# A change to a kernel

A Trainium2 kernel in raw Bass. Each change is traced through the code before it is run; then its result is given, and at the end why.

## The inputs

From the reference program:

~~~python
kernel_name = 'mk_gnn_preln_d2_gnn_r8_3ab9ff'
~~~

The reference program's inputs, by name, type and shape:

~~~text
x: float32 [12500, 64]
src: int32 [400000]
dst: int32 [400000]
edge_attr_64: float32 [400000, 64]
edge_weight: float32 [400000]
L0_gnn_W: float32 [64, 64]
L0_gnn_b: float32 [64]
L1_gnn_global_attr: float32 [512, 64]
L1_gnn_W1: float32 [192, 64]
L1_gnn_b1: float32 [64]
L1_gnn_W2: float32 [64, 64]
L1_gnn_b2: float32 [64]
L1_gnn_W3: float32 [64, 64]
L1_gnn_b3: float32 [64]
L1_gnn_g1: float32 [64]
L1_gnn_bt1: float32 [64]
L1_gnn_g2: float32 [64]
L1_gnn_bt2: float32 [64]
L1_gnn_g3: float32 [64]
L1_gnn_bt3: float32 [64]
~~~

## The kernel

This version passes the check below. Parts that the changes do not touch are left out, as marked.

~~~python
import concourse.bass as bass
from concourse import mybir
from contextlib import ExitStack
N = 12500
E = 400000
D = 64
P = 128
B = -(-N // P)
LAST = N - (B - 1) * P
NPAD = B * P
W = D + 1
T = 25
TT = E // P
CS = TT // T
ST = 5
KS = T // ST
KB = ST * B
UB = 5
HU = 7
HV = 16
HT = 15
# ... lines 22 to 24 left out
HR = HU * HT
HC = HV * HT
# ... lines 27 to 29 left out
TA = 18
NT = (E - EG) // P
NB = NT // TA
SPAN = 7
KEY = SPAN * B
KH = KEY // 2
RA = TA * SPAN
BI = 5
NI = CS // UB - 2
TB = BI * TA
# ... lines 40 to 66 left out
def gnn_kernel(nc, x, src, dst, ea, ew, w0, b0, gattr, w1, b1, w2, b2, w3, b3, g1, bt1, g2, bt2, g3, bt3, out):
    f32, bf16, f16, i32 = mybir.dt.float32, mybir.dt.bfloat16, mybir.dt.float16, mybir.dt.int32
    ALU, ACT, AX = mybir.AluOpType, mybir.ActivationFunctionType, mybir.AxisListType
# ... lines 70 to 85 left out
    with ctx:
        def sb(name, shape, dt=f32):
            return ctx.enter_context(nc.sbuf_tensor(name, shape, dt))
        def sem(name):
            return ctx.enter_context(nc.semaphore(name))
        VT = sb("VT", [P, (B + 1) * P])
        AT = sb("AT", [P, (B + 1) * P])
        Hs = sb("Hs", [P, B * D])
        S1 = sb("S1", [P, HP // 2 + 1 + UB * T * W])
# ... lines 95 to 101 left out
        EB = HP // 2 + 1
# ... lines 103 to 113 left out
        cmask = AT[0:HR, 12230:12230 + HC]
# ... lines 115 to 132 left out
        sel_u = sb("sel_u", [HR, HU])
        row_u = sb("row_u", [P, 2])
# ... lines 135 to 137 left out
        pick = sb("pick", [HU, HU, 2])
        nrow = sb("nrow", [1, B])
        src_c = sb("src_c", [P, UB, T], i32)
        sidx = sb("sidx", [P, UB, T], i32)
# ... lines 142 to 151 left out
        iota_i = sb("iota_i", [P, P], i32)
        iota_f = sb("iota_f", [P, P])
        iota_b = sb("iota_b", [P, P], bf16)
        mod_i = sb("mod_i", [P, P], i32)
        pid_i = sb("pid_i", [P, 1], i32)
        pid_f = sb("pid_f", [P, 1])
        pmod_i = sb("pmod_i", [P, 1], i32)
        pmod_f = sb("pmod_f", [P, 1])
        ident = sb("ident", [P, P])
        fold = sb("fold", [P, P])
        before = sb("before", [P, P])
        before_h = sb("before_h", [P, P], f16)
        last_row = sb("last_row", [P, P])
        ones = sb("ones", [P, P])
# ... lines 166 to 175 left out
        tmm_i = sb("tmm_i", [NB, 2, TA], i32)
        tmm_f = sb("tmm_f", [NB, 2, TA])
# ... lines 178 to 188 left out
        arow_i = sb("arow_i", [TB, 3, P], i32)
        ahl_i = sb("ahl_i", [TB, 2, P], i32)
        arow = sb("arow", [TB, 5, P])
        aw_b = sb("aw_b", [TB, P], bf16)
        abase_i = sb("abase_i", [TB, 1], i32)
        abase = sb("abase", [TB, 1])
        abatch = sb("abatch", [TB, BI])
        batch_of = sb("batch_of", [TB, BI])
        acol = sb("acol", [P, 2 * TB])
        pj_i = sb("pj_i", [P, 1], i32)
        pj_f = sb("pj_f", [P, 2])
# ... lines 200 to 203 left out
        rown = sb("rown", [P, BI])
        roh = sb("roh", [P, P])
        MT_sb = sb("MT_sb", [P, RA])
        M_sb = sb("M_sb", [P, D])
        tile_of = sb("tile_of", [TB, RA])
        slot_of = sb("slot_of", [P, 1])
# ... lines 210 to 213 left out
        tio_i = S1[0:TB, EB + 1800:EB + 1800 + RA].bitcast(i32)
        slot_i = S1[:, EB + 2000:EB + 2000 + RA].bitcast(i32)
        slot_f = S1[:, EB + 2200:EB + 2200 + RA]
        slot_m = S1[:, EB + 2400:EB + 2400 + RA]
        mod_f = S1[:, EB + 2600:EB + 2600 + P]
        rt_i = S1[:, EB + 2800:EB + 2800 + 2 * HR].rearrange("p (k n) -> p k n", k=2).bitcast(i32)
        rt_f = S1[:, EB + 3050:EB + 3050 + 2 * HR].rearrange("p (k n) -> p k n", k=2)
        ct_i = S1[:, EB + 3300:EB + 3300 + HC].bitcast(i32)
        cmul = VT[0:HR, DB + 1000:DB + 1000 + HC]
# ... lines 223 to 243 left out
        MT_ps = [PS[n * D:(n + 1) * D, 5 * 512:5 * 512 + RA] for n in range(2)]
        MT_all = bank(5, RA)
        small_ps = PS[:, 3 * 512 + 448:3 * 512 + 464]
        M_ps = PS[0:RA, 3 * 512 + 128:3 * 512 + 192]
        aT_ps = bank(6, 5 * TB).rearrange("p (n t) -> p n t", t=TB)
        ab_ps = PS[0:RA, 6 * 512 + 5 * TB:6 * 512 + 5 * TB + BI]
        aw_ps = bank(3, P, D)
        iota_ps = bank(4, P)
        cnt_ps = bank(5, HC, HR)
        cntT_ps = bank(6, HU, HV * ST)
        ex_ps = bank(7, HV * ST, HU)
        tot_ps = PS[0:HU, 7 * 512 + 100:7 * 512 + 101]
        rb_ps = PS[0:HU, 7 * 512 + 102:7 * 512 + 103]
        row_ps = bank(4, (B + 1) * ST, 2)
# ... lines 258 to 272 left out
        s_src = sem("src_loaded")
# ... lines 274 to 277 left out
        s_const = sem("constants_ready")
# ... lines 279 to 297 left out
        s_bp2 = sem("pair_tables_product")
        s_pt = sem("pair_tables_ready")
        s_O = sem("bucket_one_hots_ready")
        s_L = sem("chunk_starts_product")
        s_R = sem("chunk_ends_ready")
# ... lines 303 to 308 stand in the diff
        s_sc = [sem(f"edge_rows_scattered_{q}") for q in range(UB)]
        s_ip = sem("iota_in_psum")
        s_mw = sem("chunk_weighted")
        s_xc = sem("centred")
        s_sq = sem("squared")
# ... lines 314 to 319 left out
        s_Hs = sem("h_table_rows_in_sbuf")
# ... lines 321 to 331 left out
        s_ap = sem("tile_weights_product")
        s_ke = sem("tile_weights_in_sbuf")
# ... lines 334 to 342 left out
        s_wp = sem("chunk_product")
        s_wa = sem("chunk_added")
# ... lines 345 to 348 left out
        s_pa = sem("pair_added")
# ... lines 350 to 359 left out
        s_fok = sem("extra_buffers_free")
# ... lines 361 to 363 left out
        s_fm = sem("extra_product")
# ... lines 365 to 384 left out
        cuts = [2 + (2 * UB - 2) * i // NG for i in range(NG + 1)]
        block = ctx.enter_context(nc.Block())
        @block.sync
        def _(sp):
# ... lines 389 to 396 left out
            def load_batches(g, b, nb):
                sp.wait_ge(s_ak, g)
                for n in range(3):
                    a = tile_v[n][ds(b * TA, nb * TA), :]
                    sp.dma_start(arow_i[0:nb * TA, n, :], a.bitcast(i32) if n == 2 else a).then_inc(s_al, 16)
            def load_chunk(c, q):
                for to, a in zip((gsrc_i, gdst_i, gew), chunk_of):
                    sp.dma_start(to[:, q, 0:TG], a[ds(c * P, P), :]).then_inc(s_gm[q], 16)
            def refill(c, q, rounds):
# ... lines 406 to 411 stand in the diff
            for n, w in enumerate((w0, w1[0:D, :], w1[D:2 * D, :], w2, w3)):
                for o in (0, D):
                    sp.dma_start(Wd[o:o + D, n, o:o + D], w).then_inc(s_w, 16)
            sp.dma_start(Wo[:, D:P], w1[D:2 * D, :]).then_inc(s_w, 16)
# ... lines 416 to 422 left out
            sp.dma_start(brow[:, :], b0.rearrange("(o d) -> o d", o=1).broadcast_to([P, D])).then_inc(s_w, 16)
            load_chunk(0, 0)
            load_chunk(1, 1)
            for n in range(3):
                a = tile_v[n][0:TA, :]
                sp.dma_start(arow_i[0:TA, n, :], a.bitcast(i32) if n == 2 else a).then_inc(s_al, 16)
            sp.wait_ge(s_vb, 1)
            for q in range(UB):
                load_rows(q, q)
            sp.dma_start(dst_all, dst_chunks).then_inc(s_da, 16)
            sp.dma_start(dst_rest, dst_batches).then_inc(s_da, 16)
            hv = h_tab.rearrange("(b p) d -> p b d", p=P)
            for i in range(NG):
                if 0 < i <= UB:
                    refill(UB + i - 1, i - 1, 1)
                sp.wait_ge(s_Hs, i + 2)
                sp.dma_start(hv[:, i * GB:(i + 1) * GB, :],
                             Hs[:, i * GC:(i + 1) * GC].rearrange("p (b d) -> p b d", d=D)).then_inc(s_Ho[i % 2], 16)
                if i == 1:
# ... lines 442 to 446 left out
                    with nc.allow_non_contiguous_dma(reason="one row for all partitions"):
                        sp.dma_start(bases[:, :], base_d.rearrange("(o c) f -> o (c f)", o=1).broadcast_to([P, 2 * RB])).then_inc(s_bl, 16)
            load_batches(1, 1, BI)
            with sp.Fori(0, NI - 1) as i:
                load_batches(i + 2, BI * i + BI + 1, BI)
                for j in range(BI):
                    refill(UB * i + 2 * UB + j, j, i + 2)
            load_batches(NI + 1, NB - BI, BI)
            for j in range(BI):
                refill(UB * NI + UB + j, j, NI + 1)
            sp.wait_ge(s_pt, 1)
            for q in range(UB):
                sp.wait_ge(s_sc[q], 16 * T * (NI + 2))
# ... lines 460 to 465 left out
            def next_chunk(c, q):
                sp.wait_ge(s_wp, c + 1)
# ... lines 468 to 470 left out
            with sp.Fori(0, NL) as i:
# ... lines 472 to 477 left out
            for c in range(2 * NL + 2, CA):
                next_chunk(c, c % 2)
                if c == 2 * NL + 2:
# ... lines 481 to 487 left out
                    with nc.allow_non_contiguous_dma(reason="one row for 64 partitions"):
                        for q in range(2):
                            sp.dma_start(Hs[q * D:(q + 1) * D, :].rearrange("p (j n) -> p j n", n=P),
                                         rec_d.rearrange("o (j q n) -> o q j n", q=2, n=P)[:, q].broadcast_to([D, B // 2, P])).then_inc(s_rl, 16)
            sp.wait_ge(s_zero, 2)
            load_x(X2)
            sp.wait_ge(s_wa, CA + 2)
            extra = sp.value_load(nf_i[0:1, 0:1], min_val=0, max_val=CS)
            with sp.If(extra > 0), sp.Fori(0, extra) as i:
                sp.wait_ge(s_fok, i + 1)
# ... lines 498 to 509 left out
        def _(pool):
            g = nc.gpsimd
            g.iota(iota_i[:, :], pattern=[[1, P]], base=0, channel_multiplier=0)
            g.iota(pid_i[:, :], pattern=[[0, 1]], base=0, channel_multiplier=1)
            g.iota(iotar_i.rearrange("p (b s) -> p b s", s=ST), pattern=[[1, B], [0, ST]], base=0, channel_multiplier=0)
            g.iota(iotak_i, pattern=[[1, KEY]], base=0, channel_multiplier=0)
            g.iota(iotap_i, pattern=[[1, NP]], base=0, channel_multiplier=0)
            g.iota(node_i, pattern=[[1, B]], base=1, channel_multiplier=B)
            g.iota(tio_i.rearrange("p (t d) -> p t d", d=SPAN), pattern=[[1, TA], [0, SPAN]], base=0, channel_multiplier=0)
            g.iota(rt_i[:, 0, :], pattern=[[1, HU], [0, HT]], base=0, channel_multiplier=0)
# ... lines 520 to 530 stand in the diff
            def gather(c, q, rounds):
                pool.wait_ge(s_gm[q], 48 * rounds)
                pool.wait_ge(s_wp, c + 1)
                pool.sem_inc(s_pace, 1)
                for t in range(TG):
# ... lines 536 to 542 stand in the diff
            pool.wait_ge(s_sc[1], 16 * T * (NI + 2))
            pool.wait_ge(s_O, KS * CS + KS)
            pool.wait_ge(s_Ho[0], 16 * 4)
            pool.wait_ge(s_Ho[1], 16 * 3)
            with pool.Fori(0, CA // 2) as i:
# ... lines 548 to 550 left out
            pool.wait_ge(s_wa, CA + 2)
            extra = pool.value_load(nf_i[0:1, 0:1], min_val=0, max_val=CS)
            with pool.If(extra > 0), pool.Fori(0, extra) as i:
                pool.wait_ge(s_fl, 48 * i + 48)
                pool.sem_inc(s_pace, 1)
                for t in range(T):
                    pool.indirect_dma_start(
                        out=xgat[:, t * D:(t + 1) * D], out_offset=None, in_=h_tab,
# ... lines 559 to 565 stand in the diff
            def square(n, xc, sq):
                act.wait_ge(s_xc, n + 1)
                nc.scalar.activation(sq, xc, ACT.Square).then_inc(s_sq, 1)
            def deviation(n, q):
                act.wait_ge(s_var, n + 1)
                nc.scalar.activation(ln_r[:, q, :], ln_v[:, q, :], ACT.Sqrt, bias=eps_t[:, :], scale=1.0 / D).then_inc(s_std, 1)
            def transposed_h(n, hT):
                act.wait_ge(s_hTp, n + 1)
                nc.scalar.copy(hT, T_all).then_inc(s_hTs, 1)
            def next_starts(m):
                act.wait_ge(s_R, m + 1)
# ... lines 577 to 582 stand in the diff
            column(2, 2, 1)
            next_starts(1)
            for q in range(3, UB):
                column(q, q, 1)
            square(0, xc1[:, 0, :], sq1[:, 0, :])
            for i in range(NG):
# ... lines 589 to 595 left out
                if 0 < i <= UB:
                    column(UB + i - 1, i - 1, 2)
            def tile_weights(b, k):
                for h in range(2):
                    act.wait_ge(s_ap, 2 * (TA * b + k) + h + 5)
                    nc.scalar.copy(A_out[:, h * (B // 2):(h + 1) * (B // 2), k * SPAN:(k + 1) * SPAN],
                                   A_ps[(2 * k + h) % 3].rearrange("p (h d) -> p h d", d=SPAN)).then_inc(s_ke, 1)
# ... lines 603 to 605 left out
            def batch_columns(b):
                act.wait_ge(s_Mp, b + 1)
                nc.scalar.copy(M_sb[0:RA, :], M_ps).then_inc(s_Ms, 1)
            def tiles(b, before):
                batch_rows(before)
                for k in range(TA):
                    tile_weights(b, k)
                    if k == 2:
                        batch_columns(before)
            for k in range(TA):
                tile_weights(0, k)
            with act.Fori(0, NI) as i:
                for j in range(BI):
                    column(UB * i + 2 * UB + j, j, i + 3)
                    next_starts(UB * i + 2 * UB + j)
                    tiles(BI * i + j + 1, BI * i + j)
# ... lines 622 to 630 left out
            def pair(p, j, rounds):
# ... lines 632 to 634 left out
                nc.scalar.drain()
                act.wait_ge(s_pa, p)
                for t in range(UT):
                    nc.scalar.activation(poh[:, j % PR, t * P:(t + 1) * P], iota_f[:, :], ACT.Abs,
                                         bias=nprel[:, MADE[j] % 2, t:t + 1])
                nc.scalar.drain()
                nc.scalar.activation(poh[:, j % PR, :], poh[:, j % PR, :], ACT.Relu, bias=ones[:, 0:1],
# ... lines 642 to 647 left out
            with act.Fori(0, NL) as i:
# ... lines 649 to 701 left out
        def _(dve):
            V = nc.vector
            def fence():
                V.drain()
# ... lines 706 to 716 left out
            V.memset(ones[:, :], 1.0)
            V.drain().then_inc(s_zero, 1)
            dve.wait_ge(s_iota, 1)
            V.tensor_copy(iota_f[:, :], iota_i[:, :])
            V.tensor_copy(iota_b[:, :], iota_i[:, :])
# ... lines 722 to 724 left out
            V.tensor_copy(rt_f, rt_i)
            V.memset(hots_u[0][:, :, 0, :], 1.0)
            V.memset(hots_u[1][:, :, 0, :], 1.0)
            V.memset(hi_b[:, TT:HP], -1.0)
            V.memset(v_b[:, TT:HP], -1.0)
# ... lines 730 to 786 stand in the diff
                    up = V.tensor_tensor(rank_ps[(k + 1) % 2], rank_ps[k % 2], O[:, k, :], ALU.add)
                    if k == KS - 1:
                        up.then_inc(s_R, 1)
                    hot = O[:, k, :].rearrange("p (b s) -> p s b", s=ST)
                    ranks_of = rank_ps[k % 2].rearrange("p (b s) -> p s b", s=ST)
                    for s in range(ST):
                        done = V.tensor_tensor_reduce(out=Xr[:, s * B:(s + 1) * B], in0=hot[:, s, :], in1=ranks_of[:, s, :],
                                                      scale=1.0, scalar=0.0, op0=ALU.mult, op1=ALU.add,
                                                      accum_out=at[:, k * ST + s:k * ST + s + 1])
# ... lines 796 to 804 stand in the diff
            V.tensor_scalar(v_i, src_i, 7, HV - 1, ALU.arith_shift_right, ALU.bitwise_and)
            fence()
            V.tensor_copy(v_b[:, 0:TT], v_i)
            V.drain().then_inc(s_vb, 1)
            dve.wait_ge(s_hb, 1)
            for i in range(HS):
# ... lines 811 to 813 left out
                v_g = v_b[:, t0:t1].rearrange("p (g t) -> p g t", t=HT)
                if i >= 2:
                    dve.wait_ge(s_hp, i - 1)
                for u in range(1, HU):
                    V.tensor_scalar(hots_u[i % 2][:, 0:n, u, :], hi_g, HV * u - 0.5, None, ALU.is_ge)
# ... lines 819 to 824 stand in the diff
            fence()
            V.tensor_reduce(csum[:, :].rearrange("p (v s) -> p v s", s=ST),
                            cmul.rearrange("p (v r s) -> p v s r", v=HV, s=ST), AX.X, ALU.add).then_inc(s_cs2, 1)
            dve.wait_ge(s_ct, 1)
            V.tensor_copy(cntT[:, :], cntT_ps).then_inc(s_ctT, 1)
# ... lines 830 to 832 left out
            V.tensor_copy(tot_u[:, 1:2], rb_ps)
            fence()
            V.tensor_scalar(off_u[:, :], ex_ps, tot_u[:, 1:2], None, ALU.add).then_inc(s_ou, 1)
            dve.wait_ge(s_ob, 1)
# ... lines 837 to 843 stand in the diff
            V.tensor_reduce(mm_i[0:CA, 1:2], dst_all, AX.X, ALU.max)
            V.tensor_reduce(tmm_i[:, 0, :], tiles_b, AX.X, ALU.min)
            V.tensor_reduce(tmm_i[:, 1, :], tiles_b, AX.X, ALU.max)
            fence()
            V.tensor_copy(mm_f[0:CA, :], mm_i[0:CA, :])
            V.tensor_copy(tmm_f[:, :, :], tmm_i[:, :, :])
            V.tensor_reduce(bmm_i[:, 0:1], tmm_i[:, 0, :], AX.X, ALU.min)
            V.tensor_reduce(bmm_i[:, 1:2], tmm_i[:, 1, :], AX.X, ALU.max)
            fence()
            V.tensor_copy(bmm_f[:, :], bmm_i[:, :])
            V.tensor_tensor(tmm_f[:, 1, :], tmm_f[:, 1, :], tmm_f[:, 0, :], ALU.subtract)
            V.tensor_copy(base_f[0:CA, 0:1], mm_f[0:CA, 0:1])
            V.tensor_tensor(mm_f[0:CA, 1:2], mm_f[0:CA, 1:2], mm_f[0:CA, 0:1], ALU.subtract)
            fence()
            V.tensor_copy(base_f[0:NB, 1:2], bmm_f[:, 0:1])
            V.tensor_reduce(badf[0:NB, 0:1], tmm_f[:, 1, :], AX.X, ALU.max)
            V.tensor_tensor(badf[0:NB, 1:2], bmm_f[:, 1:2], bmm_f[:, 0:1], ALU.subtract)
            V.tensor_scalar(badf[0:CA, 2:3], mm_f[0:CA, 1:2], float(P) - 0.5, None, ALU.is_gt)
            fence()
            V.tensor_copy(base_w[:, :], base_f[:, :])
            V.tensor_scalar(badf[0:NB, 0:1], badf[0:NB, 0:1], float(SPAN) - 0.5, None, ALU.is_gt)
            V.tensor_scalar(badf[0:NB, 1:2], badf[0:NB, 1:2], float(P) - 0.5, None, ALU.is_gt)
            V.drain().then_inc(s_bs, 1)
            V.tensor_tensor(badf[:, 0:1], badf[:, 0:1], badf[:, 1:2], ALU.add)
            fence()
            V.tensor_tensor(badf[:, 3:4], badf[:, 0:1], badf[:, 2:3], ALU.add)
            V.drain().then_inc(s_nw, 1)
            def mean_and_centre(xg, xc):
                V.tensor_reduce(ln_s[:, :], by_block(xg), AX.X, ALU.add)
                fence()
                V.tensor_scalar(ln_m[:, :], ln_s[:, :], 1.0 / D, None, ALU.mult)
                fence()
                V.tensor_tensor(by_block(xc), by_block(xg), ln_m[:, :].unsqueeze(2).broadcast_to([P, GB, D]),
                                ALU.subtract).then_inc(s_xc, 1)
            def normalise(n, q, xc, sq, hg):
                dve.wait_ge(s_sq, n + 1)
                V.tensor_reduce(ln_v[:, q, :], by_block(sq), AX.X, ALU.add).then_inc(s_var, 1)
                scale(n, q, xc, hg)
            def scale(n, q, xc, hg):
# ... lines 883 to 885 left out
                V.scalar_tensor_tensor(out=by_block(hg), in0=by_block(xc), scalar=0.0,
                                       in1=ln_q[:, :].unsqueeze(2).broadcast_to([P, GB, D]),
                                       op0=ALU.max, op1=ALU.mult).then_inc(s_h, 1)
            def table_rows(i):
                dve.wait_ge(s_Hp, i + 1)
                V.tensor_tensor(by_block(Hs[:, i * GC:(i + 1) * GC]), by_block(V_all),
                                brow[:, :].unsqueeze(1).broadcast_to([P, GB, D]), ALU.add).then_inc(s_Hs, 1)
# ... lines 893 to 895 left out
            for i in range(NG):
                if i + 1 < NG:
                    mean_and_centre(X1[:, (i + 1) * GC:(i + 2) * GC], xc1[:, (i + 1) % 2, :])
                for m in range(cuts[i], cuts[i + 1]):
                    ranks(m, m % UB, m % 2, freed=16 * T if m >= UB else None)
# ... lines 901 to 904 left out
            starts = orow[:, :].rearrange("p (b s) -> p b s", s=ST)[:, :, 0]
            V.tensor_tensor(nrow[:, :], starts[:, 1:B + 1], starts[:, 0:B], ALU.subtract).then_inc(s_nr, 1)
# ... lines 907 to 911 left out
            V.tensor_tensor(stf[:, 1:2], stf[:, 0:1], nbk[:, :], ALU.add)
            V.tensor_scalar(stf[:, 2:3], nbk[:, :], 0.5, None, ALU.is_gt)
            fence()
            V.tensor_scalar(sti[:, 1:2], stf[:, 1:2], 1.0, None, ALU.subtract)
            fence()
            V.tensor_single_scalar(sti[:, 2:3], sti[:, 0:1], UNIT - 1, ALU.bitwise_and)
            V.tensor_single_scalar(sti[:, 1:2], sti[:, 1:2], 10, ALU.arith_shift_right)
            fence()
            V.tensor_single_scalar(sti[:, 0:1], sti[:, 0:1], 10, ALU.arith_shift_right)
# ... lines 921 to 924 left out
            V.tensor_scalar(stf[:, 6:7], stf[:, 4:5], 0.5, None, ALU.is_gt)
            fence()
            V.scalar_tensor_tensor(out=stf[:, 3:4], in0=stf[:, 3:4], scalar=1.0, in1=stf[:, 5:6],
                                   op0=ALU.add, op1=ALU.subtract)
            V.tensor_tensor(stf[:, 6:7], stf[:, 6:7], stf[:, 2:3], ALU.mult)
            fence()
            V.tensor_tensor(stf[:, 3:4], stf[:, 3:4], stf[:, 2:3], ALU.mult)
            V.drain().then_inc(s_cn, 1)
            dve.wait_ge(s_cu, 1)
            V.tensor_copy(stf[:, 4:5], cum_ps)
            V.tensor_tensor(stf[:, 7:8], cum_ps, stf[:, 3:4], ALU.add)
            fence()
            V.tensor_scalar(c1, iotap_f, stf[:, 7:8], None, ALU.is_ge)
            V.tensor_scalar(c2, iotap_f, stf[:, 4:5], stf[:, 6:7], ALU.is_ge, ALU.mult)
            V.drain().then_inc(s_cc, 1)
            dve.wait_ge(s_bp2, 1)
            V.tensor_scalar(bases2[:, :], beta_ps, float(P), 1.0, ALU.mult, ALU.add)
            V.tensor_scalar(beta_i, beta_ps[0:1, :], float(P), None, ALU.mult)
            V.tensor_tensor(iotap_f[32:33, :], iotap_f[32:33, :], dup_ps[32:33, :], ALU.subtract)
            fence()
            V.tensor_scalar(tau_i, iotap_f[32:33, :], float(NU - 1), float(P), ALU.min, ALU.mult)
            V.drain().then_inc(s_pt, 1)
            dve.wait_ge(s_cum, 1)
            V.tensor_scalar(outs[:, :], small_ps[:, 6:7], 0.5, OUTSIDE, ALU.is_gt, ALU.mult)
            V.tensor_scalar(nf_f[:, :], small_ps[0:1, 6:7], 0.5, float(CS), ALU.is_gt, ALU.mult)
            V.tensor_tensor(bias[:, 0:1], small_ps[:, 1:2], vecs[:, 0:1], ALU.add).then_inc(s_b1, 1)
# ... lines 951 to 954 left out
            def keys(g, nt):
                dve.wait_ge(s_al, 48 * g + 48)
                V.tensor_reduce(abase_i[0:nt, :], arow_i[0:nt, 1, :], AX.X, ALU.min)
                V.tensor_single_scalar(ahl_i[0:nt, 0, :], arow_i[0:nt, 0, :], 7, ALU.arith_shift_right)
                V.tensor_single_scalar(ahl_i[0:nt, 1, :], arow_i[0:nt, 0, :], P - 1, ALU.bitwise_and)
# ... lines 960 to 967 left out
                V.tensor_scalar(arow[0:nt, 0, :], arow[0:nt, 0, :], abase[0:nt, :], outs[0:nt, :], ALU.subtract, ALU.add)
                V.tensor_scalar(abatch[0:nt, :], batch_of[0:nt, :], abase[0:nt, :], None, ALU.mult)
                V.tensor_tensor(arow[0:nt, 3, :], w, arow[0:nt, 2, :], ALU.subtract)
                fence()
                V.scalar_tensor_tensor(out=arow[0:nt, 0, :], in0=ahl_i[0:nt, 0, :], scalar=float(SPAN), in1=arow[0:nt, 0, :],
                                       op0=ALU.mult, op1=ALU.add)
# ... lines 974 to 977 left out
                V.tensor_tensor(arow[0:nt, 3, :], arow[0:nt, 3, :], arow[0:nt, 4, :], ALU.subtract).then_inc(s_ak, 1)
            def columns(g, b, nb):
                dve.wait_ge(s_at, g + 1)
                V.tensor_copy(acol[:, :].rearrange("p (n t) -> p n t", t=TB)[:, :, 0:nb * TA], aT_ps[:, 0:2, 0:nb * TA])
                V.tensor_scalar(rown[0:RA, 0:nb], ab_ps[:, 0:nb], slot_of[0:RA, :], None, ALU.add)
                fence()
                V.tensor_tensor(rown[0:RA, 0:nb], rown[0:RA, 0:nb],
                                bases[0:RA, :].rearrange("p (c f) -> p f c", f=2)[:, 1, ds(b, nb)], ALU.subtract)
                fence()
            def add_batch(b):
# ... lines 988 to 990 left out
                V.tensor_tensor(a, a, aw_ps, ALU.add)
            def tiles(b, j, before=None):
                for k in range(TA):
                    t = j * TA + k
                    if before is not None or k:
                        dve.wait_ge(s_ap, 2 * (TA * b + k))
                    V.tensor_scalar(khot[:, k % 3, :], iota_k[:, :], acol[:, t:t + 1], None, ALU.is_equal)
                    V.scalar_tensor_tensor(out=wlo[:, k % 3, :, :], in0=iota_b[:, :].unsqueeze(1).broadcast_to([P, 3, P]),
                                           scalar=acol[:, TB + t:TB + t + 1], in1=aT_ps[:, 2:5, t:t + 1].broadcast_to([P, 3, P]),
                                           op0=ALU.is_equal, op1=ALU.mult).then_inc(s_kh, 1)
                    if k == 9:
                        if before is not None:
                            add_batch(before)
                        V.tensor_scalar(roh[0:RA, :], iota_f[0:RA, :], rown[0:RA, j:j + 1], None, ALU.is_equal).then_inc(s_ro, 1)
            keys(0, TA)
# ... lines 1006 to 1008 left out
            with dve.Fori(0, NI) as i:
                for j in range(BI):
# ... lines 1011 to 1013 left out
                    ranks(UB * i + 2 * UB + j, j, j % 2, freed=16 * T * i + 32 * T)
                    if j == 0:
                        columns(i + 1, b, BI)
# ... lines 1017 to 1020 left out
            V.tensor_copy(iota_ps, iota_i[:, :])
            fence()
            def chunk(c, q, rounds):
# ... lines 1024 to 1026 left out
                V.tensor_scalar(drel[:, 0:TG], drel[:, 0:TG], bases[:, ds(2 * c, 1)], outs[:, :], ALU.subtract, ALU.add)
                fence()
                dve.wait_ge(s_wp, c + 2)
                V.tensor_tensor(S_oh.rearrange("p (t i) -> p t i", i=P),
                                iota_ps.unsqueeze(1).broadcast_to([P, TG, P]),
                                drel[:, 0:TG].unsqueeze(2).broadcast_to([P, TG, P]), ALU.is_equal).then_inc(s_S, 1)
            def add_chunk(c):
                to = dve.value_load(bases_i[0:1, ds(2 * c, 1)], min_val=0, max_val=N - 1)
                dve.wait_ge(s_wp, c + 3)
                a = AT[0:D, ds(to, P)]
                V.tensor_tensor(a, a, win_ps[0][0:D, :], ALU.add)
                fence()
                V.tensor_tensor(a, a, win_ps[0][D:P, :], ALU.add)
                V.drain().then_inc(s_wa, 1)
            def add_chunk_odd(c):
                to = dve.value_load(bases_i[0:1, ds(2 * c, 1)], min_val=0, max_val=N - 1)
                dve.wait_ge(s_wp, c + 3)
                a = AT[0:D, ds(to, P)]
                V.tensor_tensor(a, a, win_ps[1][0:D, :], ALU.add)
                fence()
                V.tensor_tensor(a, a, win_ps[1][D:P, :], ALU.add)
                V.drain().then_inc(s_wa, 1)
            def pair(p, j, rounds):
                q = j % LR
                dve.wait_ge(s_ld[q], 16 * rounds)
                V.tensor_scalar(prel[:, MADE[j] % 2, :], ld[:, q, :, D], bases2[:, ds(p, 1)], None, ALU.subtract)
                fence()
                V.tensor_tensor(poh[:, j % PR, :].rearrange("p (t i) -> p t i", i=P),
                                iota_ps.unsqueeze(1).broadcast_to([P, UT, P]),
                                prel[:, MADE[j] % 2, :].unsqueeze(2).broadcast_to([P, UT, P]), ALU.is_equal).then_inc(s_oh, 1)
            def add_pair(p, j):
# ... lines 1058 to 1060 left out
                V.tensor_tensor(a, a, pair_ps[j % 3], ALU.add)
                V.drain().then_inc(s_pa, 1)
            for q in range(UB):
                dve.wait_ge(s_sc[q], 16 * T * (NI + 2))
# ... lines 1065 to 1068 left out
            with dve.Fori(0, NL) as i:
# ... lines 1070 to 1084 left out
            V.drain().then_inc(s_vt, 1)
            def edge_part(i):
                for h in range(2):
                    dve.wait_ge(s_ep, 2 * i + h + 1)
                    V.tensor_tensor(VT[:, 2 * i * GC + h * H0:2 * i * GC + H0 + h * H1], E_ps[i % 2][h],
                                    Hs[:, i * GC + h * H0:i * GC + H0 + h * H1], ALU.mult).then_inc(s_em, 1)
            for c in range(2 * NL + 1, CA):
                (add_chunk_odd if c % 2 == 0 else add_chunk)(c - 1)
                chunk(c, c % 2, c // 2 + 1)
                if c == 2 * NL + 1:
# ... lines 1095 to 1099 left out
                    V.tensor_tensor(cnt_s[:, :], cnt_s[:, :], node_f[:, :], ALU.mult).then_inc(s_rc, 1)
# ... lines 1101 to 1104 left out
                if c == 2 * NL + 4:
# ... lines 1106 to 1109 left out
                    V.drain().then_inc(s_zero, 1)
            add_chunk(CA - 1)
            extra = dve.value_load(nf_i[0:1, 0:1], min_val=0, max_val=CS)
            with dve.If(extra > 0), dve.Fori(0, extra) as i:
# ... lines 1114 to 1116 left out
                V.tensor_tensor(rows, rows, gew[:, 0, :].unsqueeze(2).broadcast_to([P, T, D]), ALU.mult)
                V.tensor_copy(drel[:, :], gdst_i[:, 0, :])
                fence()
                with dve.Fori(0, B) as j:
                    dve.wait_ge(s_fm, i * B + j + 1)
                    V.tensor_tensor(Sx.rearrange("p (t i) -> p t i", i=P), iota_f[:, :].unsqueeze(1).broadcast_to([P, T, P]),
                                    drel[:, :].unsqueeze(2).broadcast_to([P, T, P]), ALU.is_equal).then_inc(s_fs, 1)
                    dve.wait_ge(s_fm, i * B + j + 2)
                    V.tensor_scalar(drel[:, :], drel[:, :], float(P), None, ALU.subtract)
                    a = AT[0:D, ds(j * P, P)]
                    V.tensor_tensor(a, a, f_ps, ALU.add)
                    fence()
                V.drain().then_inc(s_fok, 1)
            V.drain().then_inc(s_rest, 1)
            dve.wait_ge(s_in, 64)
            def centre(i):
                xg = X2[:, i * GC:(i + 1) * GC]
                dve.wait_ge(s_at2, i + 1)
                V.tensor_tensor(xg, xg, V_all, ALU.add).then_inc(s_na, 1)
# ... lines 1136 to 1138 left out
            for i in range(NG):
# ... lines 1140 to 1143 left out
                V.tensor_reduce(ln_v[:, q, :], by_block(sq2[:, q, :]), AX.X, ALU.add).then_inc(s_var, 1)
# ... lines 1145 to 1147 left out
            for n in range(3):
# ... lines 1149 to 1152 left out
                V.tensor_reduce(st[:, 0:1], sums[:, :], AX.X, ALU.add).then_inc(s_sum, 1)
                dve.wait_ge(s_tot, n + 1)
                V.tensor_scalar(st[:, 1:2], small_ps[:, 2:3], 1.0 / N, None, ALU.mult)
                V.tensor_scalar(st[:, 2:3], small_ps[:, 2:3], -1.0 / N, None, ALU.mult).then_inc(s_mean, 1)
                dve.wait_ge(s_dev, n + 1)
                V.tensor_tensor(st[:, 5:6], st[:, 3:4], st[:, 4:5], ALU.add).then_inc(s_vp, 1)
# ... lines 1159 to 1163 left out
                V.tensor_tensor(st[:, 9:10], st[:, 8:9], vecs[:, 3 + n:4 + n], ALU.mult)
                fence()
                V.tensor_tensor(st[:, 10:11], st[:, 9:10], st[:, 1:2], ALU.mult)
                fence()
                V.tensor_tensor(st[:, 11:12], vecs[:, 6 + n:7 + n], st[:, 10:11], ALU.subtract).then_inc(s_bn, 1)
                if n < 2:
                    V.tensor_scalar(Ws[:, :], Wd[:, 3 + n, :], st[:, 9:10], None, ALU.mult)
                    dve.wait_ge(s_bp, n + 1)
                    V.tensor_tensor(bias[:, n + 1:n + 2], small_ps[:, 4:5], vecs[:, n + 1:n + 2], ALU.add).then_inc(s_wr, 1)
            for i in range(NG):
                dve.wait_ge(s_yT, i + 1)
                V.tensor_tensor(o_rows[:, i, :], X2[:, i * GC:(i + 1) * GC], Y_ps[i % 2], ALU.add).then_inc(s_o, 1)
# ... lines 1176 to 1182 stand in the diff
                return last
            def table_product(i):
                pe.wait_ge(s_h, i + 1)
                transpose_h(hg1[:, i % 2, :]).then_inc(s_hTp, 1)
                pe.wait_ge(s_hTs, i + 1)
                pe.wait_ge(s_Hs, i + 1)
# ... lines 1189 to 1191 left out
            def starts_product(m, first=False):
                pe.wait_ge(s_O, KS * m + KS)
                if first:
                    mm(rank_ps[0], ones[0:1, :], starts_r[0:1, :], start=True, stop=False)
                else:
                    pe.wait_ge(s_X, m)
                    pe.wait_ge(s_nx, m)
                    mm(rank_ps[0], last_row[:, :], starts_r[:, :], start=True, stop=False)
                for k in range(KS):
                    last = mm(rank_ps[0], before_h[:, :], O[:, k, :], start=False, stop=(k == KS - 1))
                last.then_inc(s_L, 1)
            for i in range(HS):
                pe.wait_ge(s_hot, i + 1)
                groups = (min(HP, (i + 1) * HG) - i * HG) // HT
                for g in range(groups):
                    last = mm(cnt_ps, hots_u[i % 2][:, g, :, :].rearrange("p k t -> p (k t)"),
# ... lines 1208 to 1213 stand in the diff
            mm(ex_ps, cntT[:, :], before[0:HV * ST, 0:HV * ST], start=True, stop=True)
            mm(tot_ps, cntT[:, :], ones[0:HV * ST, 0:1], start=True, stop=True).then_inc(s_ex, 1)
            pe.wait_ge(s_tu, 1)
            mm(rb_ps, before[0:HU, 0:HU], tot_u[:, 0:1], start=True, stop=True).then_inc(s_rb, 1)
            pe.wait_ge(s_ou, 1)
            for u in range(HU):
                w = min(HV * ST, (B + 1) * ST - u * HV * ST)
                last = mm(row_ps[:, u * HV * ST:u * HV * ST + w], pick[:, u, :], off_u[:, 0:w], start=True, stop=True)
# ... lines 1222 to 1232 left out
            mm(st_ps[:, 0:1], orow[:, :].rearrange("p (b s) -> p b s", s=ST)[:, 0:B, 0], ones[0:1, 0:1], start=True, stop=True)
            mm(st_ps[:, 1:2], nrow[:, :], ones[0:1, 0:1], start=True, stop=True).then_inc(s_st, 1)
            pe.wait_ge(s_cn, 1)
            mm(cum_ps, before[0:B, 0:B], stf[:, 3:4], start=True, stop=True).then_inc(s_cu, 1)
            pe.wait_ge(s_cc, 1)
            mm(beta_ps, ones[0:B, :], c1, start=True, stop=True)
            mm(dup_ps, ones[0:B, :], c2, start=True, stop=True).then_inc(s_bp2, 1)
            pe.wait_ge(s_nw, 1)
            mm(small_ps[:, 6:7], ones[:, :], badf[:, 3:4], start=True, stop=True)
            mm(small_ps[:, 1:2], w1c[:, :], gcol[:, :], start=True, stop=True).then_inc(s_cum, 1)
            def transposed(g, nb):
                nt = nb * TA
                pe.wait_ge(s_ak, g + 1)
                mm(ab_ps[:, 0:nb], tile_of[0:nt, :], abatch[0:nt, 0:nb], start=True, stop=True)
                for n in range(5):
                    last = nc.tensor.transpose(aT_ps[:, n, 0:nt], arow[0:nt, n, :], ident[0:nt, 0:nt])
                last.then_inc(s_at, 1)
            def batch_columns(b):
                pe.wait_ge(s_MT, b + 1)
                mm(M_ps, MT_sb[:, :], fold[:, 0:D], start=True, stop=True).then_inc(s_Mp, 1)
            def batch_sum(b):
                pe.wait_ge(s_ro, b + 1)
                pe.wait_ge(s_Ms, b + 1)
                mm(aw_ps, M_sb[0:RA, :], roh[0:RA, :], start=True, stop=True).then_inc(s_aw, 1)
            def tiles(b, before=None, chunk=None):
                for k in range(TA):
                    pe.wait_ge(s_kh, TA * b + k + 1)
                    for h in range(2):
                        pe.wait_ge(s_ke, 2 * (TA * b + k) + h + 1)
# ... lines 1262 to 1264 left out
                        last.then_inc(s_ap, 1)
                    if before is not None and k == 1:
                        batch_columns(before)
                    if before is not None and k == 5:
                        batch_sum(before)
                    if chunk is not None and k == 8:
                        starts_product(chunk)
            def batch_rows(b, h0, h1):
                if h0 == 0:
                    pe.wait_ge(s_ke, 2 * TA * b + 2 * TA + 3)
                for h in range(h0, h1):
                    last = mm(MT_ps[h % 2], Hs[:, h * D:(h + 1) * D], A[:, h * RA:(h + 1) * RA], start=(h < 2), stop=(h >= B - 2))
# ... lines 1277 to 1280 left out
            with pe.Fori(0, NI) as i:
                for j in range(BI):
                    b = BI * i + j
                    batch_rows(b, 0, B // 7)
                    if j == 0:
                        transposed(i + 1, BI)
                    batch_rows(b, B // 7, B)
                    tiles(b + 1, b, UB * i + 2 * UB + j + 1)
# ... lines 1289 to 1291 left out
            def window(c, q):
                pe.wait_ge(s_S, c + 1)
                pe.wait_ge(s_mw, c + 1)
                pe.wait_ge(s_wa, c + 1)
# ... lines 1296 to 1299 left out
                last.then_inc(s_wp, 1)
            def pair(p, j, made):
                pe.wait_ge(s_oha if BY_ACT[j] else s_oh, made)
                pe.wait_ge(s_pa, p + 3)
# ... lines 1304 to 1309 left out
            with pe.Fori(0, NL) as i:
# ... lines 1311 to 1334 left out
            with pe.If(extra > 0), pe.Fori(0, extra) as i:
                with pe.Fori(0, B) as j:
# ... lines 1337 to 1339 left out
                    last.then_inc(s_fm, 1)
            pe.wait_ge(s_rest, 1)
            def node_sums(i):
                for b in range(GB):
                    last = nc.tensor.transpose(V_all[:, b * D:(b + 1) * D], AT[0:D, (i * GB + b) * P:(i * GB + b + 1) * P],
                                               ident[0:D, 0:D])
                last.then_inc(s_at2, 1)
            def first_layer(i):
# ... lines 1348 to 1350 left out
                for h in range(2):
# ... lines 1352 to 1354 left out
                    mm(Z_ps[0][h], ident[:, :], VT[:, 2 * i * GC + h * H0:2 * i * GC + H0 + h * H1],
# ... lines 1356 to 1364 left out
            for n in range(3):
# ... lines 1366 to 1373 left out
                mm(small_ps[:, 2:3], fold[:, :], st[:, 0:1], start=True, stop=True).then_inc(s_tot, 1)
                pe.wait_ge(s_vp, n + 1)
                mm(small_ps[:, 3:4], fold[:, :], st[:, 5:6], start=True, stop=True).then_inc(s_vtot, 1)
# ... lines 1377 to 1403 left out
~~~

## The check

Each version is built for the chip and then run in the instruction-level simulator with its race detector on. The run must end, and the outputs must be finite and agree with the reference within bounds. A version can fail by a data race, a semaphore race, a deadlock, NaN or inf, wrong values, a read of memory that it has not written, or a refusal by the build. The simulator fills memory that was never written with NaN and refuses most reads of bytes that still belong to an earlier tile. The race detector takes semaphore waits and drains, with what follows from them, as order. Queue order serves between TensorE's matmuls and transposes, except in the row-tile case below; on another engine it does not order a compute instruction's write after an earlier compute instruction's read, whatever the distance. It also counts as data races, when nothing orders them, two engines on one PSUM bank and 32-partition quadrant, reads included; two matmuls from different row tiles of one tiling mode into one bank and quadrant; and two Pool instructions in which different Q7 cores both read or both write the same 16 partitions, the cores being counted from each operand's start partition. A wait on an engine's compute instruction covers its earlier compute instructions. Most reads of SBUF or PSUM bytes last written under another tensor's name are refused, padding included.

## Change 1, to the kernel above

~~~diff
--- before.py
+++ after.py
@@ -303,6 +303,7 @@
         s_nx = sem("next_starts_in_sbuf")
         s_X = sem("ranks_taken")
         s_pos = sem("positions_ready")
+        s_p0 = sem("positions_of_a_first_step_ready")
         s_pace = sem("pool_passed_a_wait")
         s_col = sem("payload_column_ready")
         s_es = [sem(f"edge_rows_loaded_{q}") for q in range(UB)]
@@ -406,6 +407,7 @@
                 sp.wait_ge(s_sc[q], 16 * T * rounds)
                 load_rows(c, q)
             sp.dma_start(src_i, src_v).then_inc(s_src, 16)
+            sp.wait_ge(s_src, 16)
             sp.wait_ge(s_zero, 1)
             sp.dma_start(units_v[E // UT:NU * P, :], zrow).then_inc(s_da, 16)
             load_x(X1)
@@ -520,11 +522,14 @@
             g.iota(rt_i[:, 1, :], pattern=[[0, HU], [1, HT]], base=0, channel_multiplier=0)
             g.iota(ct_i, pattern=[[0, HV], [1, HT]], base=0, channel_multiplier=0)
             g.iota(slot_i, pattern=[[0, TA], [1, SPAN]], base=0, channel_multiplier=0).then_inc(s_iota, 1)
-            def scatter(c, q):
-                pool.wait_ge(s_pos, c + 1)
+            def scatter(c, q, by_step=False):
+                if not by_step:
+                    pool.wait_ge(s_pos, c + 1)
                 pool.wait_ge(s_col, c + 1)
                 pool.sem_inc(s_pace, 1)
                 for t in range(T):
+                    if by_step and t % ST == 0:
+                        pool.wait_ge(s_p0, t // ST + 1)
                     pool.indirect_dma_start(
                         out=sorted_d, out_offset=bass.IndirectOffsetOnAxis(ap=sidx[:, q, t:t + 1], axis=0),
                         in_=es[:, q, t, :], in_offset=None).then_inc(s_sc[q], 16)
@@ -536,7 +541,9 @@
                     pool.indirect_dma_start(
                         out=gat[:, q, t * D:(t + 1) * D], out_offset=None, in_=h_tab,
                         in_offset=bass.IndirectOffsetOnAxis(ap=gsrc_i[:, q, t:t + 1], axis=0)).then_inc(s_g[q], 16)
-            with pool.Fori(0, NI + 2) as i:
+            for q in range(UB):
+                scatter(q, q, by_step=(q == 0))
+            with pool.Fori(1, NI + 2) as i:
                 for q in range(UB):
                     scatter(UB * i + q, q)
             pool.wait_ge(s_sc[0], 16 * T * (NI + 2))
@@ -559,7 +566,6 @@
                         in_offset=bass.IndirectOffsetOnAxis(ap=gsrc_i[:, 0, t:t + 1], axis=0)).then_inc(s_fd, 16)
         @block.scalar
         def _(act):
-            act.wait_ge(s_const, 1)
             def column(c, q, rounds):
                 act.wait_ge(s_es[q], 32 * rounds)
                 nc.scalar.activation(es[:, q, :, D], src_c[:, q, :], ACT.Identity, bias=ones[:, 0:1]).then_inc(s_col, 1)
@@ -577,6 +583,7 @@
                 nc.scalar.copy(starts_r[:, :], rank_ps[KS % 2]).then_inc(s_nx, 1)
             act.wait_ge(s_hi, 1)
             nc.scalar.copy(hi_b[:, 0:TT], hi_i).then_inc(s_hb, 1)
+            act.wait_ge(s_const, 1)
             column(0, 0, 1)
             column(1, 1, 1)
             next_starts(0)
@@ -730,57 +737,59 @@
             V.tensor_copy(node_f[:, :], node_i)
             V.tensor_copy(pid_f[:, :], pid_i[:, :])
             V.tensor_copy(slot_f, slot_i)
-            V.tensor_single_scalar(mod_i[:, :], iota_i[:, :], D - 1, ALU.bitwise_and)
-            V.tensor_single_scalar(pmod_i[:, :], pid_i[:, :], D - 1, ALU.bitwise_and)
-            V.tensor_scalar(pj_i[:, :], pid_i[:, :], 57, None, ALU.mult)
-            fence()
-            V.tensor_single_scalar(pj_i[:, :], pj_i[:, :], 10, ALU.arith_shift_right)
-            fence()
-            V.tensor_copy(pj_f[:, 0:1], pj_i[:, :])
-            fence()
-            V.scalar_tensor_tensor(out=pj_f[:, 1:2], in0=pj_f[:, 0:1], scalar=-float(TA), in1=pid_f[:, :],
-                                   op0=ALU.mult, op1=ALU.add)
-            V.tensor_scalar(batch_of[:, :], iota_f[0:TB, 0:BI], pj_f[0:TB, 0:1], None, ALU.is_equal)
-            fence()
-            V.tensor_copy(mod_f, mod_i[:, :])
-            V.tensor_copy(pmod_f[:, :], pmod_i[:, :])
-            V.tensor_scalar(ident[:, :], iota_f[:, :], pid_f[:, :], None, ALU.is_equal)
-            V.tensor_scalar(before[:, :], iota_f[:, :], pid_f[:, :], None, ALU.is_gt)
-            V.tensor_scalar(before_h[:, :], iota_f[:, :], pid_f[:, :], None, ALU.is_gt)
-            V.tensor_scalar(last_row[:, :], ones[:, :], pid_f[:, :], float(P - 1), ALU.mult, ALU.is_equal)
-            V.tensor_scalar(tile_of[:, :], tio_i, pj_f[0:TB, 1:2], None, ALU.is_equal)
-            V.tensor_scalar(slot_m, iota_f[:, 0:RA], pid_f[:, :], None, ALU.is_equal)
-            fence()
-            V.tensor_copy(pick[:, :, :], ident[0:HU, 0:HU].unsqueeze(2).broadcast_to([HU, HU, 2]))
-            V.tensor_tensor(rt_f, rt_f, slot_m[:, 0:HR].unsqueeze(1).broadcast_to([P, 2, HR]), ALU.mult)
-            fence()
-            V.tensor_reduce(row_u[:, :], rt_f, AX.X, ALU.add)
-            fence()
-            V.tensor_scalar(cmask, ct_i[0:HR, :], row_u[0:HR, 1:2], None, ALU.is_equal)
-            V.tensor_scalar(sel_u[:, :], iota_f[0:HR, 1:HU + 1], row_u[0:HR, 0:1], None, ALU.is_equal)
-            fence()
-            V.scalar_tensor_tensor(out=sel_u[:, :], in0=iota_f[0:HR, 0:HU], scalar=row_u[0:HR, 0:1], in1=sel_u[:, :],
-                                   op0=ALU.is_equal, op1=ALU.subtract)
-            V.tensor_scalar(fold[:, :], mod_f, pmod_f[:, :], None, ALU.is_equal)
-            V.tensor_tensor(slot_m, slot_m, slot_f, ALU.mult)
-            fence()
-            V.tensor_reduce(slot_of[:, :], slot_m, AX.X, ALU.add)
-            V.drain().then_inc(s_const, 1)
-            V.drain().then_inc(s_ap, 4)
-            V.drain().then_inc(s_ke, 3)
-            V.drain().then_inc(s_Hs, 1)
-            V.drain().then_inc(s_wp, 2)
-            V.drain().then_inc(s_wa, 2)
-            V.drain().then_inc(s_pa, 5)
-            V.drain().then_inc(s_fok, 1)
-            V.drain().then_inc(s_fm, 1)
+            def constants():
+                V.tensor_single_scalar(mod_i[:, :], iota_i[:, :], D - 1, ALU.bitwise_and)
+                V.tensor_single_scalar(pmod_i[:, :], pid_i[:, :], D - 1, ALU.bitwise_and)
+                V.tensor_scalar(pj_i[:, :], pid_i[:, :], 57, None, ALU.mult)
+                fence()
+                V.tensor_single_scalar(pj_i[:, :], pj_i[:, :], 10, ALU.arith_shift_right)
+                fence()
+                V.tensor_copy(pj_f[:, 0:1], pj_i[:, :])
+                fence()
+                V.scalar_tensor_tensor(out=pj_f[:, 1:2], in0=pj_f[:, 0:1], scalar=-float(TA), in1=pid_f[:, :],
+                                       op0=ALU.mult, op1=ALU.add)
+                V.tensor_scalar(batch_of[:, :], iota_f[0:TB, 0:BI], pj_f[0:TB, 0:1], None, ALU.is_equal)
+                fence()
+                V.tensor_copy(mod_f, mod_i[:, :])
+                V.tensor_copy(pmod_f[:, :], pmod_i[:, :])
+                V.tensor_scalar(ident[:, :], iota_f[:, :], pid_f[:, :], None, ALU.is_equal)
+                V.tensor_scalar(before[:, :], iota_f[:, :], pid_f[:, :], None, ALU.is_gt)
+                V.tensor_scalar(before_h[:, :], iota_f[:, :], pid_f[:, :], None, ALU.is_gt)
+                V.tensor_scalar(last_row[:, :], ones[:, :], pid_f[:, :], float(P - 1), ALU.mult, ALU.is_equal)
+                V.tensor_scalar(tile_of[:, :], tio_i, pj_f[0:TB, 1:2], None, ALU.is_equal)
+                V.tensor_scalar(slot_m, iota_f[:, 0:RA], pid_f[:, :], None, ALU.is_equal)
+                fence()
+            def constants_used_from_counting():
+                V.tensor_copy(pick[:, :, :], ident[0:HU, 0:HU].unsqueeze(2).broadcast_to([HU, HU, 2]))
+                V.tensor_tensor(rt_f, rt_f, slot_m[:, 0:HR].unsqueeze(1).broadcast_to([P, 2, HR]), ALU.mult)
+                fence()
+                V.tensor_reduce(row_u[:, :], rt_f, AX.X, ALU.add)
+                fence()
+                V.tensor_scalar(cmask, ct_i[0:HR, :], row_u[0:HR, 1:2], None, ALU.is_equal)
+                V.tensor_scalar(sel_u[:, :], iota_f[0:HR, 1:HU + 1], row_u[0:HR, 0:1], None, ALU.is_equal)
+                fence()
+                V.scalar_tensor_tensor(out=sel_u[:, :], in0=iota_f[0:HR, 0:HU], scalar=row_u[0:HR, 0:1], in1=sel_u[:, :],
+                                       op0=ALU.is_equal, op1=ALU.subtract)
+                V.tensor_scalar(fold[:, :], mod_f, pmod_f[:, :], None, ALU.is_equal)
+                V.tensor_tensor(slot_m, slot_m, slot_f, ALU.mult)
+                fence()
+                V.tensor_reduce(slot_of[:, :], slot_m, AX.X, ALU.add)
+                V.drain().then_inc(s_const, 1)
+                V.drain().then_inc(s_ap, 4)
+                V.drain().then_inc(s_ke, 3)
+                V.drain().then_inc(s_Hs, 1)
+                V.drain().then_inc(s_wp, 2)
+                V.drain().then_inc(s_wa, 2)
+                V.drain().then_inc(s_pa, 5)
+                V.drain().then_inc(s_fok, 1)
+                V.drain().then_inc(s_fm, 1)
             def one_hots(m):
                 for k in range(KS):
                     V.tensor_tensor(O[:, k, :].rearrange("p (b s) -> p b s", s=ST),
                                     iota_r[:, :].rearrange("p (b s) -> p b s", s=ST),
                                     hi_b[:, ds(m * T + k * ST, ST)].unsqueeze(1).broadcast_to([P, B, ST]),
                                     ALU.is_equal).then_inc(s_O, 1)
-            def ranks(m, q, n, freed=None):
+            def ranks(m, q, n, freed=None, by_step=False):
                 dve.wait_ge(s_L, m + 1)
                 at = pos_f[:, n, :]
                 for k in range(KS):
@@ -796,9 +805,14 @@
                     if k == KS - 1:
                         done.then_inc(s_X, 1)
                     fence()
+                    if by_step:
+                        V.tensor_copy(sidx[:, q, k * ST:(k + 1) * ST], at[:, k * ST:(k + 1) * ST]).then_inc(s_p0, 1)
                 if freed is not None:
                     dve.wait_ge(s_sc[q], freed)
-                V.tensor_copy(sidx[:, q, :], at).then_inc(s_pos, 1)
+                if by_step:
+                    V.drain().then_inc(s_pos, 1)
+                else:
+                    V.tensor_copy(sidx[:, q, :], at).then_inc(s_pos, 1)
                 one_hots(m + 1)
             dve.wait_ge(s_src, 16)
             V.tensor_single_scalar(hi_i, src_i, 7, ALU.arith_shift_right).then_inc(s_hi, 1)
@@ -819,6 +833,9 @@
                 for v in range(HV):
                     last = V.tensor_scalar(hots_v[i % 2][:, 0:n, v, :], v_g, float(v), None, ALU.is_equal)
                 last.then_inc(s_hot, 1)
+                if i == 1:
+                    constants()
+            constants_used_from_counting()
             one_hots(0)
             dve.wait_ge(s_hp, HS)
             V.tensor_tensor(cmul, cnt_ps, cmask, ALU.mult)
@@ -837,7 +854,7 @@
             V.tensor_copy(starts_r[0:1, :], row_ps[0:1, 0:KB])
             V.tensor_copy(orow[:, :], row_ps[0:1, :]).then_inc(s_dig, 1)
             for m in range(2):
-                ranks(m, m, m)
+                ranks(m, m, m, by_step=(m == 0))
             dve.wait_ge(s_da, 48)
             tiles_b = dst_rest.rearrange("b (t e) -> b t e", e=P)
             V.tensor_reduce(mm_i[0:CA, 0:1], dst_all, AX.X, ALU.min)
@@ -1176,7 +1193,6 @@
         @block.tensor
         def _(pe):
             mm = nc.tensor.matmul
-            pe.wait_ge(s_const, 1)
             def transpose_h(hg):
                 for j in range(GP):
                     last = nc.tensor.transpose(T_ps[j], hg[:, j * P:(j + 1) * P], ident[:, :])
@@ -1208,6 +1224,7 @@
                               hots_v[i % 2][:, g, :, :].rearrange("p k t -> p (k t)"),
                               start=(i == 0 and g == 0), stop=(i == HS - 1 and g == groups - 1))
                 last.then_inc(s_hp, 1)
+            pe.wait_ge(s_const, 1)
             pe.wait_ge(s_cs2, 1)
             mm(cntT_ps, csum[:, :], sel_u[:, :], start=True, stop=True).then_inc(s_ct, 1)
             pe.wait_ge(s_ctT, 1)
~~~

### Trace

1. The hunks in order.
   - Semaphore `s_p0` is added.
   - SP: `sp.wait_ge(s_src, 16)` is added after the `src_i` load.
   - Pool: `scatter` gains `by_step`, with waits on `s_p0`. It touches `sidx`, `es`, `sorted_d`, `s_sc`, `s_col`.
   - Pool: the first trip of the scatter loop is unrolled and `Fori` starts at 1.
   - ACT: the `s_const` wait moves below the `hi_b` copy.
   - DVE: the constants become `constants()` and `constants_used_from_counting()`. They touch `mod_f`, `tio_i`, `slot_m`, `slot_f`, `rt_f`, `ct_i`, `cmask`, `ident`, `fold`, `before`, and the seed increments.
   - DVE: `ranks` gains `by_step`, writing `sidx` in five pieces and signalling `s_p0`.
   - DVE: the two constant functions are called at `i == 1` of the counting loop and after that loop.
   - DVE: `ranks(m, m, m, by_step=(m == 0))`.
   - PE: the `s_const` wait moves below the counting matmuls.

2. The SP wait. `src_i` is SP's first load, with +16 on `s_src`. The wait for 16 depends on that DMA alone, and DVE's own `dve.wait_ge(s_src, 16)` reads the same count. There is no cycle; it only delays the later loads.

3. Step-wise scatter counts. T = 25 and ST = 5, so KS = 5. `ranks(0, 0, 0, by_step=True)` increments `s_p0` once per k, reaching 5. Pool waits at t = 0, 5, 10, 15, 20 for 1, 2, 3, 4, 5. At t = 5 it reads `sidx[:, 0, 5:6]`, written by the k = 1 copy of columns 5:10. The counts meet. The copy reads `at` columns written by `accum_out` in the same k, and the `fence()` before it drains DVE, so the read after write is ordered. Nothing reads `sidx[:, 0]` earlier, so skipping `freed` is safe. `s_pos` still gets one increment, on a drain, and chunk 1 waits for 2.

4. Pool loop. The unrolled calls cover chunks 0 to 4, then i = 1 .. NI+1 covers 5 to UB*(NI+2)-1. Each chunk still adds 16*T to its `s_sc[q]`, so the final wait of 16*T*(NI+2) is still reached. `s_pace` gets the same number of increments.

5. ACT. The early `nc.scalar.copy(hi_b[:, 0:TT], hi_i)` follows `s_hi`, which sits on the write of `hi_i`. No constant is an operand. The `memset` of `hi_b[:, TT:HP]` is a disjoint range. `column` uses `ones`, and comes after `s_const`. ACT's `s_hb` no longer needs the constants, so DVE's `dve.wait_ge(s_hb, 1)` before the counting loop does not wait on something DVE does later. No deadlock here.

6. PE. The counting matmuls read `hots_u` and `hots_v` after `s_hot`. The `memset` of row 0 of `hots_u` is an earlier DVE instruction, covered by that wait. They need none of `ident`, `before` or `pick`. The next user, `mm(cntT_ps, csum, sel_u)`, follows both `s_const` and `s_cs2`. DVE's waits on `s_hp` inside the loop are met by PE with no constant, so no cycle arises.

7. Seeds. `s_ap` 4, `s_ke` 3, `s_wp` 2 and so on now come later, but before `one_hots(0)`. PE and ACT increments of these come after their `s_const` waits. The values are unchanged.

8. Scratch lifetimes. The constants' inputs are views of S1: `tio_i` at EB+1800..EB+1926 (RA = 18*7 = 126), `slot_f` at EB+2200..2326, `slot_m` at EB+2400..2526, `mod_f` at EB+2600..2728, `rt_f` at EB+3050..3260 (HR = 7*15 = 105, twice), `ct_i` at EB+3300..3540 (HC = 240). What else lives there? S1 has `HP // 2 + 1 + UB * T * W` columns and `EB = HP // 2 + 1`, leaving 5*25*65 = 8125 columns from EB. That is exactly the size of `es`, indexed as `es[:, q, t, :]` with the payload in column D of W = 65. The line defining `es` is left out; the size expression gives its place. One q takes 1625 columns: q = 0 is EB..EB+1625, q = 1 EB+1625..3250, q = 2 EB+3250..4875. So `tio_i`, `slot_f`, `slot_m`, `mod_f` and most of `rt_f` lie in `es` of q = 1, and `ct_i` plus the end of `rt_f` in q = 2.

9. Who orders the loads of `es` after the scratch reads? SP does `sp.wait_ge(s_vb, 1)` and then `for q in range(UB): load_rows(q, q)`, with completions on `s_es[q]` for ACT's `column`, which handles `es`. Before the change, DVE ran all the constants, with their drains and `s_const`, ahead of `V.drain().then_inc(s_vb, 1)`, so `s_vb` covered every scratch read. After it, DVE order is: `hi_i`, `v_i`, `v_b`, `V.drain().then_inc(s_vb, 1)`, wait `s_hb`, counting trips 0 and 1, `constants()`, remaining trips, `constants_used_from_counting()`. SP is therefore released before `constants()` starts.

10. Is some other wait holding SP? Its printed waits before the loads are `s_src`, `s_zero` and `s_vb`; none follows the constants. The new `s_src` wait is met before DVE even computes `hi_i`. The body of `load_rows` is left out, but `refill` places its own `s_sc` wait outside it, and nothing printed suggests a wait on `s_const` inside. The `s_const` waits shown are on ACT and PE, and both sit on the consumer side.

11. Following the collision: `load_rows(1, 1)` writes `es` of q = 1 by DMA while DVE writes `mod_f` and `slot_m`, reads `tio_i`, and multiplies `rt_f` by `slot_m`. `load_rows(2, 2)` writes over `ct_i` before `cmask` is made from it. These are DMA writes against DVE reads and writes with no semaphore between. The Trainium skill says on its DMA page that the completion semaphore is the ordering a kernel author has; DVE waits on no `s_es` here. The edge rows loaded could also be overwritten by `mod_f` and `slot_m`. The overlap is unordered whatever the actual timing.

12. Checking `iota_ps`, `cmul` and `cmask`: `cmask` is in AT and `cmul` in VT; PE's counting bank is 5 and no constant writes PSUM. Whether `hots` shares AT with `cmask` cannot be seen; it is not needed for the finding.

13. Weighing: the semaphore counts, the step-wise indices and the moved waits on ACT and PE close. The `s_vb` signal used to stand for "the constants are finished with S1" and no longer does. The forecast is an unordered DMA write against DVE accesses in S1 columns EB+1800..EB+3540, reported as a data race before any wrong value could be compared. The reservation is the unprinted `es` and `load_rows` lines.

Verdict before the run: it fails with a data race (chance of passing: 7 in 100).

### Result

The version failed with a data race.

~~~text
RaceCondition: Single-core race (core 0)
WRITE(S1) without proper synchronization with prior op READ(S1) which is DVE instruction #84, but this WRITE is only synchronized with DVE instructions through #26. The current op is SDMA packets on HWDGE queue of SP (qSPDynamicHW) engines 0,1,2,3,4,5,6,7,8,9,10,11,12,13,14,15 (#49 on engine 0).
Prior Instruction I-3961 : DVE TensorScalarPtr out=[dt.float32@tile_of_set:[[126, 90], [1, 126]]] in=[dt.int32@S1_set+3376:[[9701, 90], [1, 126]], dt.float32@pj_f_set+1:[[2, 90], [1, 1]]] op0=AluOpType.is_equal reverse0=False op1=AluOpType.bypass reverse1=False apply_transpose=False is_tensor_scalar_addr=False is_scalar_tensor_tensor=False is_tensor_tensor_scan=False negate_second_output=False 
Current Instruction I-104 :  SP DMACopy out=[dt.float32@S1_set+3201:[[9701, 128], [65, 25], [1, 64]]] in=[dt.float32@in_edge_attr_64_set+1600:[[200000, 128], [64, 25], [1, 64]]] queue=qSPDynamicHW mode=Copy oob_is_err=True cce_op=AluOpType.bypass single_packet=False ant_dge_precooked=True  update:S[edge_rows_loaded_1]+=16
~~~

## Trying a fix

Steps 8 to 11 found it. DVE #84 is the `tile_of` comparison, reading `tio_i` at S1+3376 (EB = 1576). The write at S1+3201 is EB+1625, the load of `es` for q = 1. `s_vb` covers DVE only through #26; SP needs `s_const` before `load_rows`.

~~~diff
--- before.py
+++ after.py
@@ -430,4 +430,5 @@
                 sp.dma_start(arow_i[0:TA, n, :], a.bitcast(i32) if n == 2 else a).then_inc(s_al, 16)
             sp.wait_ge(s_vb, 1)
+            sp.wait_ge(s_const, 1)
             for q in range(UB):
                 load_rows(q, q)
~~~

`s_const` rises on a drain after the last read of the S1 scratch, so every `load_rows` then follows it. DVE reaches that drain with Pool's iotas, `src_i`, ACT's copy and PE's counting products, none of which needs edge rows, so no cycle forms. The risk is an unprinted view, such as `v_i` or `hots_u`, that now overwrites scratch before the delayed constants read it, and would give wrong values. Chance of passing: 82 in 100.

The patched version passed the check.

The run confirms that the printed order is enough for the check; the patched version was not run on a chip. The patch cures the fault and keeps every hunk of the change. It gives up any overlap of the first five `load_rows`, and of the `dst_all` and `dst_rest` loads behind them, with DVE's counting loop and the constants; only PE's last counting products may still run beside them. Of the printed scratch, only q = 1 and q = 2 meet it, so a wait ahead of those two loads is another place, which was not run.

## Why change 1 failed

The rule that decides the case comes from the message: a write must be ordered after an earlier read of the same bytes, and between SP's DMA and DVE only a wait can do that here. Before the change, DVE's queue put every constant ahead of the increment of `s_vb`, so SP's wait on it also freed the scratch, though its name speaks only of `v_b`.

A chip can be harmed: the Trainium skill's overview calls unsynchronised access to the same memory a real hazard. Overwritten scratch can give wrong constants, and DVE's late scratch writes could spoil edge rows; the timing is not run.

The trace in hindsight. Steps 8 to 11 decided it and hold. Recounted: 5*25*65 = 8125, and 1576 + 8125 = 9701, the row width in the message. Step 8 rested on the unprinted definition of `es` and step 10 on the unprinted body of `load_rows`; the message bears both out for q = 1. The overlap of q = 2 with `ct_i` is likely by the same layout but is not named. Step 12 left open what else shares AT with `cmask`, and the forecast for the patch left open whether an unprinted view overwrites scratch early; the patched version leaves both as they are and passed. No second fault was named.

To carry over. When work is moved past a semaphore increment on its engine, list every waiter on that increment and check whether what it does afterwards writes bytes that the moved work reads or writes, or reads bytes that the moved work writes. Such a waiter needs another order after the moved work.
